# Two transformer layers: causal rotary attention and gated feed-forward, two sequences

A Trainium2 kernel in Tile, and a series of changes to it. Each change is traced through the code, then its result is given.

The kernel runs four phases, one per layer and sequence, and each phase walks 40 attention steps in which `scores` computes transposed score blocks on TensorE and ScalarE copies them into `s` tiles. Later stages mask each run's last step on GpSimd, find maxima on VectorE, subtract and exponentiate, add the blocks into `acc` on GpSimd, and six steps after `scores` multiply by `v` in `weighted` and form sums in `total`. Projections, feed-forward products and output products are queued in `Fill`, which issues them between attention steps by cost, through the three PSUM slots of `p_m`. `tc.manual_schedule()` leaves each engine's issue order to the code, and Tile adds the waits between engines and gives every SBUF and PSUM tile a slot at its first write. Results of attention and feed-forward are added into `x` on VectorE and stored through the `x_mid` DRAM tiles or `out`.

## The inputs

The reference program's inputs, by name, type and shape:

~~~text
L0_attn_X: float32 [2, 1024, 512]
L0_attn_Wq: float32 [512, 512]
L0_attn_Wk: float32 [512, 512]
L0_attn_Wv: float32 [512, 512]
L0_attn_Wo: float32 [512, 512]
L0_ffn_w_gate: float32 [2048, 512]
L0_ffn_w_up: float32 [2048, 512]
L0_ffn_w_down: float32 [512, 2048]
L1_attn_Wq: float32 [512, 512]
L1_attn_Wk: float32 [512, 512]
L1_attn_Wv: float32 [512, 512]
L1_attn_Wo: float32 [512, 512]
L1_ffn_gate_w: float32 [1408, 512]
L1_ffn_up_w: float32 [1408, 512]
L1_ffn_down_w: float32 [512, 1408]
L1_ffn_gate_s: float32 [1408]
L1_ffn_up_s: float32 [1408]
L1_ffn_down_s: float32 [512]
~~~

## The kernel

This version passes the check below.

~~~python
from contextlib import ExitStack
import numpy as np
import concourse.bass as bass
import concourse.tile as tile
from concourse import mybir
from concourse.bass import ts
from concourse.masks import make_identity
from concourse._compat import with_exitstack
F32 = mybir.dt.float32
AF = mybir.ActivationFunctionType
ALU = mybir.AluOpType
AX = mybir.AxisListType
PSUM = bass.MemoryType.PSUM
DRAM = bass.MemoryType.DRAM
P = 128
B, T, D, H = 2, 1024, 512, 16
DH = D // H
NT = B * T
TB = 512
QC = T // P
DC = D // P
HG = P // DH
NG = H // HG
QB = 256
NQB = T // QB
SQ = 32
NSQ = QB // SQ
EPS = 1e-5
SCALE = DH ** -0.5
MASKED = -(2.0 ** 100)
HIDDEN = (2048 // P, 1408 // P)
SLICE = 4
LAG = 6
SWAP = ([d ^ 1 for d in range(DH)], [(d + DH // 2) % DH for d in range(DH)])
@with_exitstack
def two_layers(ctx: ExitStack, tc: tile.TileContext, x_in, attn_w, ffn_w, ffn_s, rope, out):
    nc = tc.nc
    ctx.enter_context(tc.manual_schedule())
    def pool(name, bufs, space=None):
        return ctx.enter_context(tc.tile_pool(name=name, bufs=bufs, **({"space": space} if space else {})))
    const = pool("const", 1)
    xp = pool("xp", 1)
    wqk_p = pool("wqk", 1)
    wv_p = pool("wv", 1)
    wo_p = pool("wo", 2)
    tab_p = pool("tab", 1)
    wgu_p = pool("wgu", 2)
    wd_p = pool("wd", SLICE)
    hp = pool("hp", 2 * SLICE)
    qk_p = pool("qk", 2)
    op = pool("op", 2)
    tp = pool("tp", 2 * (LAG + 1))
    acc_p = pool("acc", 1)
    mb_p = pool("mb", 2)
    tmp = pool("tmp", 2)
    small = pool("small", 2)
    dram = pool("dram", 4, DRAM)
    xd = pool("xd", 1, DRAM)
    p_st = pool("p_st", 2, PSUM)
    p_av = pool("p_av", 1, PSUM)
    p_m = pool("p_m", 3, PSUM)
    ident = const.tile([P, P], F32, tag="ident", name="ident")
    make_identity(nc, ident)
    eps = const.tile([P, 1], F32, tag="eps", name="eps")
    nc.gpsimd.memset(eps, EPS)
    ones = const.tile([P, DH], F32, tag="ones", name="ones")
    nc.gpsimd.memset(ones, 1.0)
    gate_s, up_s, down_s = ffn_s
    gs = const.tile([P, gate_s.shape[1]], F32, tag="gs", name="gs")
    us = const.tile([P, up_s.shape[1]], F32, tag="us", name="us")
    ds_ = const.tile([P, D], F32, tag="ds", name="ds")
    phases = [(layer, b) for layer in range(2) for b in range(B)]
    x_mid = [xd.tile([P, D], F32, tag=f"xm{t}", name=f"xm{t}") for t in range(NT // P)]
    x, xnT, oT, qkT, v, tables = {}, {}, {}, {}, {}, {}
    def source(ph, t):
        layer, b = phases[ph]
        return x_in[ts(b * QC + t, P), :] if layer == 0 else x_mid[b * QC + t]
    stats, raw_x = {}, {}
    def load_raw(ph, t):
        if ph == 0:
            raw_x[ph, t] = x[ph, t]
            return
        raw_x[ph, t] = tmp.tile([P, D], F32, tag="xs", name=f"xr{ph}_{t}")
        nc.sync.dma_start(out=raw_x[ph, t], in_=source(ph, t))
    def ln_stats(ph, t):
        tb, q = divmod(t, 4)
        if q == 0:
            stats[ph, tb] = small.tile([P, 4, 2], F32, tag="mv", name=f"mv{ph}_{tb}")
        st = small.tile([P, 6], F32, tag="st", name=f"st{ph}_{t}")
        nc.vector.bn_stats(st, raw_x.pop((ph, t)))
        nc.vector.bn_aggr(stats[ph, tb][:, q, :], st)
        if q == 3:
            rstd = small.tile([P, 4], F32, tag="rstd", name=f"rstd{ph}_{tb}")
            nc.scalar.activation(rstd, stats[ph, tb][:, :, 1], AF.Sqrt, bias=eps)
            nc.vector.reciprocal(rstd, rstd)
            stats[ph, tb] = (stats[ph, tb], rstd)
    normed = {}
    def ln_scale(ph, t):
        tb, q = divmod(t, 4)
        mv, rstd = stats[ph, tb]
        s = raw_x.pop((ph, t))
        n = tmp.tile([P, D], F32, tag="xs", name=f"xn{t}") if ph == 0 else s
        nc.vector.tensor_scalar(n, s, mv[:, q, 0:1], rstd[:, q : q + 1], ALU.subtract, ALU.mult)
        normed[ph, t] = n
    def ln_transpose(ph, t):
        tb, q = divmod(t, 4)
        if q == 0:
            xnT[ph, tb] = xp.tile([P, DC, TB], F32, tag=f"xnT{tb}", name=f"xnT{ph}_{tb}")
        s = normed.pop((ph, t))
        tr = p_m.tile([P, DC, P], F32, tag="m", name=f"tr{ph}_{t}")
        for c in range(DC):
            nc.tensor.transpose(tr[:, c, :], s[:, ts(c, P)], ident)
        nc.scalar.copy(xnT[ph, tb][:, :, ts(q, P)], tr)
    def load_wqk(ph, g, which):
        layer, _ = phases[ph]
        w = wqk_p.tile([P, DC, P], F32, tag=f"w{which}", name=f"w{which}{ph}_{g}")
        src = attn_w[layer]["qk".index(which)]
        nc.sync.dma_start(out=w, in_=src[:, ts(g, P)].rearrange("(c p) e -> p c e", p=P))
        wqk[ph, g, which] = w
    wqk = {}
    def project_qk(ph, g, which, half):
        layer, b = phases[ph]
        name = f"{which}{ph}_{g}"
        if half == 0:
            qkT[ph, g, which] = (wqk[ph, g, which], qk_p.tile([P, T], F32, tag=which, name=f"{name}T"))
        w, dst = qkT[ph, g, which]
        cos, sin = tables[ph]
        ps = p_m.tile([P, TB], F32, tag="m", name=f"ps_{name}_{half}")
        for c in range(DC):
            nc.tensor.matmul(ps, w[:, c, :], xnT[ph, half][:, c, :], start=(c == 0), stop=(c == DC - 1))
        if half == 1 and (ph, g) != (len(phases) - 1, NG - 1):
            load_wqk(*((ph, g + 1) if g + 1 < NG else (ph + 1, 0)), which)
        raw = tmp.tile([P, TB], F32, tag="raw", name=f"raw_{name}_{half}", bufs=1)
        swapped = tmp.tile([P, TB], F32, tag="swapped", name=f"sw_{name}_{half}", bufs=1)
        nc.scalar.activation(raw, ps, AF.Copy, scale=SCALE if which == "q" else 1.0)
        nc.vector.stream_shuffle(swapped, raw, SWAP[layer])
        cols = ts(half, TB)
        nc.gpsimd.tensor_tensor(raw, raw, cos[:, cols], ALU.mult)
        nc.vector.tensor_tensor(swapped, swapped, sin[:, cols], ALU.mult)
        nc.gpsimd.tensor_tensor(dst[:, cols], raw, swapped, ALU.add)
        if (g, which, half) == (NG - 1, "q", 1) and ph + 1 < len(phases):
            load_tables(ph + 1)
    def load_tables(ph):
        layer, b = phases[ph]
        if b > 0:
            tables[ph] = tables[ph - 1]
            return
        ts_ = []
        for n, name in enumerate(("cos", "sin")):
            t = tab_p.tile([P, T], F32, tag=name, name=f"{name}{layer}")
            nc.sync.dma_start(out=t, in_=rope[layer, n])
            ts_.append(t)
        tables[ph] = ts_
    wv = {}
    def load_wv(ph):
        layer, _ = phases[ph]
        wv[ph] = wv_p.tile([P, DC, D], F32, tag="wv", name=f"wv{ph}")
        nc.sync.dma_start(out=wv[ph], in_=attn_w[layer][2].rearrange("(c p) e -> p c e", p=P))
    def project_v(ph, t):
        ps = p_m.tile([P, D], F32, tag="m", name=f"ps_v{ph}_{t}")
        for c in range(DC):
            nc.tensor.matmul(
                ps, xnT[ph, t // 4][:, c, ts(t % 4, P)], wv[ph][:, c, :], start=(c == 0), stop=(c == DC - 1)
            )
        v[ph, t] = xp.tile([P, D], F32, tag=f"v{t}", name=f"v{ph}_{t}")
        nc.scalar.copy(v[ph, t], ps)
        if t == QC - 1 and ph + 1 < len(phases):
            load_wv(ph + 1)
    parts = {}
    def load_x(ph, t):
        layer, b = phases[ph]
        x[ph, t] = xp.tile([P, D], F32, tag=f"x{t}", name=f"x{ph}_{t}")
        nc.sync.dma_start(out=x[ph, t], in_=source(ph, t))
        parts[ph, t] = -(-HIDDEN[layer] // SLICE) + NG
    def onto_x(ph, t, ps):
        layer, b = phases[ph]
        xt = x[ph, t]
        nc.vector.tensor_tensor(xt, ps, xt, ALU.add)
        parts[ph, t] -= 1
        if parts[ph, t] == 0:
            row = b * QC + t
            nc.sync.dma_start(out=x_mid[row] if layer == 0 else out[ts(row, P), :], in_=xt)
            if ph + 1 < len(phases):
                fill.at(now[0] + 1, 0.0, lambda: load_x(ph + 1, t))
    wo = {}
    def load_wo(ph, g):
        layer, _ = phases[ph]
        wo[ph, g] = wo_p.tile([P, D], F32, tag="wo", name=f"wo{ph}_{g}")
        nc.sync.dma_start(out=wo[ph, g], in_=attn_w[layer][3][ts(g, P), :])
    def output(ph, g, t):
        ps = p_m.tile([P, D], F32, tag="m", name=f"ps_o{ph}_{g}_{t}")
        nc.tensor.matmul(ps, oT[ph, g][:, ts(t, P)], wo[ph, g], start=True, stop=True)
        if t == 0 and (ph, g) != (len(phases) - 1, NG - 1):
            load_wo(*((ph, g + 1) if g + 1 < NG else (ph + 1, 0)))
        onto_x(ph, t, ps)
    hT, wd, wgu = {}, {}, {}
    hidden_order = [(ph, k) for ph, (layer, _) in enumerate(phases) for k in range(HIDDEN[layer])]
    def load_gu(ph, k):
        layer, _ = phases[ph]
        for name, src in zip("gu", ffn_w[layer]):
            w = wgu_p.tile([P, DC, P], F32, tag=f"w{name}", name=f"w{name}{ph}_{k}")
            nc.sync.dma_start(out=w, in_=src[:, ts(k, P)].rearrange("(c p) h -> p c h", p=P))
            wgu[ph, k, name] = w
    def hidden(ph, k, tb):
        layer, b = phases[ph]
        ps = {}
        def product(name):
            ps[name] = p_m.tile([P, TB], F32, tag="m", name=f"{name}{ph}_{k}_{tb}")
            for c in range(DC):
                nc.tensor.matmul(
                    ps[name], wgu[ph, k, name][:, c, :], xnT[ph, tb][:, c, :], start=(c == 0), stop=(c == DC - 1)
                )
        def gate():
            n = hidden_order.index((ph, k)) + 1
            if tb == 0:
                if 1 < n < len(hidden_order):
                    load_gu(*hidden_order[n])
                wd[ph, k] = wd_p.tile([P, D], F32, tag="wd", name=f"wd{ph}_{k}")
                nc.sync.dma_start(out=wd[ph, k], in_=ffn_w[layer][2][ts(k, P), :])
            product("g")
            sg = tmp.tile([P, TB], F32, tag="sg", name=f"sg{ph}_{k}_{tb}")
            nc.scalar.activation(sg, ps["g"], AF.Silu, scale=1.0 if layer == 0 else gs[:, k : k + 1])
            ps["sg"] = sg
        def up():
            if tb == 1 and layer == 1:
                nc.gpsimd.tensor_tensor(wd[ph, k], wd[ph, k], ds_, ALU.mult)
            product("u")
            h = hp.tile([P, TB], F32, tag="hT", name=f"hT{ph}_{k}_{tb}")
            if layer == 0:
                nc.vector.tensor_tensor(h, ps["u"], ps["sg"], ALU.mult)
            else:
                nc.vector.scalar_tensor_tensor(h, ps["u"], us[:, k : k + 1], ps["sg"], ALU.mult, ALU.mult)
            hT[ph, k, tb] = h
        return gate, up
    def down(ph, ks, t):
        ps = p_m.tile([P, D], F32, tag="m", name=f"d{ph}_{ks[0]}_{t}")
        for k in ks:
            nc.tensor.matmul(
                ps, hT[ph, k, t // 4][:, ts(t % 4, P)], wd[ph, k], start=(k == ks[0]), stop=(k == ks[-1])
            )
        onto_x(ph, t, ps)
    class Run:
        def __init__(self, ph, g, qb):
            self.ph, self.g, self.qb = ph, g, qb
            self.name = f"{ph}_{g}_{qb}"
            self.steps = qb + 1
            self.s, self.acc = {}, [None, None]
        def scores(self, n):
            qT, kT = qkT[self.ph, self.g, "q"][1], qkT[self.ph, self.g, "k"][1]
            last = n == self.steps - 1
            st = [p_st.tile([P, 2, 4, P], F32, tag="st", name=f"sc{self.name}_{n}_{h2}") for h2 in range(2)]
            for k in range(2):
                off = 1 if last and k == 1 else 0
                for j in range(HG):
                    rows = slice(j * DH, (j + 1) * DH)
                    nc.tensor.matmul(
                        st[j // 2][:, j % 2, 2 * k + off : 2 * k + 2, :],
                        kT[rows, ts(2 * n + k, P)],
                        qT[rows, self.qb * QB + off * P : (self.qb + 1) * QB],
                        start=True,
                        stop=True,
                    )
            if n == 0:
                self.rmax = small.tile([P, NQB, 2, 2, 2, NSQ], F32, tag="rmax", name=f"rmax{self.name}")
            for h2 in range(2):
                s = self.s[n, h2] = tp.tile([P, 2, 4, P], F32, tag="s", name=f"s{self.name}_{n}_{h2}")
                if last:
                    nc.scalar.copy(s[:, :, 0:2, :], st[h2][:, :, 0:2, :])
                    nc.scalar.copy(s[:, :, 3, :], st[h2][:, :, 3, :])
                else:
                    nc.scalar.copy(s, st[h2])
        def mask(self, n):
            for h2 in range(2):
                s = self.s[n, h2]
                nc.gpsimd.memset(s[:, :, 2, :], MASKED)
                for blk in (0, 3):
                    d = s[:, :, blk, :]
                    nc.gpsimd.affine_select(
                        out=d,
                        in_=d,
                        compare_op=ALU.is_ge,
                        fill=MASKED,
                        base=0,
                        pattern=[[0, 2], [1, P]],
                        channel_multiplier=-1,
                    )
        def blocks(self, n):
            for h2 in range(2):
                nc.vector.tensor_reduce(
                    self.rmax[:, n, h2].rearrange("p j k b -> p (j k b)"),
                    self.s[n, h2].rearrange("p j b q -> p (j b q)").rearrange("p (b s) -> p b s", s=SQ),
                    AX.X,
                    ALU.max,
                    apply_transpose=True,
                )
            if n == self.steps - 1:
                self.m1 = small.tile([P, 2, 2, NSQ], F32, tag="m1", name=f"m1_{self.name}")
                two = small.tile([P, NQB, 4, NSQ], F32, tag="two", name=f"two{self.name}")
                flat = self.rmax.rearrange("p n h j k b -> p n (h j) k b")
                nc.vector.tensor_tensor(
                    two[:, : self.steps], flat[:, : self.steps, :, 0, :], flat[:, : self.steps, :, 1, :], ALU.max
                )
                nc.vector.tensor_reduce(
                    self.m1.rearrange("p h j b -> p (h j b)"),
                    two[:, : self.steps].rearrange("p n h b -> p (h b) n"),
                    AX.X,
                    ALU.max,
                )
        def maxima(self):
            tr = p_m.tile([HG * NSQ, P], F32, tag="m", name=f"mtr{self.name}")
            nc.tensor.transpose(tr, self.m1.rearrange("p h j b -> p (h j b)"), ident)
            m2 = small.tile([HG * NSQ, SQ], F32, tag="m2", name=f"m2_{self.name}")
            nc.vector.tensor_reduce(m2, tr.rearrange("c (a p) -> c p a", p=SQ), AX.X, ALU.max)
            md = dram.tile([HG * NSQ, SQ], F32, tag="md", name=f"md{self.name}")
            nc.sync.dma_start(out=md, in_=m2)
            self.mb = mb_p.tile([P, HG, QB], F32, tag="mb", name=f"mb{self.name}")
            nc.sync.dma_start(
                out=self.mb.rearrange("p j q -> p (j q)"),
                in_=md.rearrange("c s -> (c s)").partition_broadcast(P),
            )
        def exps(self, n):
            for h2 in range(2):
                s = self.s[n, h2].rearrange("p j (k b) q -> p j k (b q)", k=2)
                m = self.mb[:, 2 * h2 : 2 * h2 + 2, :].unsqueeze(2).to_broadcast([P, 2, 2, QB])
                nc.vector.tensor_tensor(s, s, m, ALU.subtract)
                nc.scalar.activation(s, s, AF.Exp)
        def summed(self, n, h2):
            if n == 0:
                self.acc[h2] = self.s[0, h2]
                return
            first = self.acc[h2]
            if n == 1:
                self.acc[h2] = acc_p.tile([P, 2, 4, P], F32, tag=f"acc{h2}", name=f"acc{self.name}_{h2}")
            nc.gpsimd.tensor_tensor(self.acc[h2], first, self.s[n, h2], ALU.add)
        def weighted(self, n):
            if n == 0:
                self.av = p_av.tile([P, 2, QB], F32, tag="av", name=f"av{self.name}")
            last = n == self.steps - 1
            for k in range(2):
                off = 1 if last and k == 1 else 0
                for j in range(HG):
                    head = self.g * HG + j
                    nc.tensor.matmul(
                        self.av[j * DH : (j + 1) * DH, 0, off * P :],
                        v[self.ph, 2 * n + k][:, ts(head, DH)],
                        self.s[n, j // 2][:, j % 2, 2 * k + off : 2 * k + 2, :].rearrange("p b q -> p (b q)"),
                        start=(n == 0 and k == 0),
                        stop=(last and k == 1),
                    )
        def total(self):
            for k in range(2):
                for j in range(HG):
                    nc.tensor.matmul(
                        self.av[j * DH : (j + 1) * DH, 1, :],
                        ones,
                        self.acc[j // 2][:, j % 2, 2 * k : 2 * k + 2, :].rearrange("p b q -> p (b q)"),
                        start=(k == 0),
                        stop=(k == 1),
                    )
            self.s = self.acc = None
        def normalise(self):
            if self.qb == 0:
                oT[self.ph, self.g] = op.tile([P, T], F32, tag="oT", name=f"oT{self.ph}_{self.g}")
            sT = tmp.tile([P, NSQ, SQ], F32, tag="sT", name=f"sT{self.name}", bufs=1)
            nc.vector.transpose(sT.rearrange("p b s -> p (b s)"), self.av[:, 1, :])
            rec = small.tile([P, NSQ], F32, tag="rec", name=f"rec{self.name}")
            nc.vector.reciprocal(rec, sT[:, :, 0])
            rT = tmp.tile([P, NSQ, SQ], F32, tag="rT", name=f"rT{self.name}", bufs=1)
            nc.vector.transpose(rT, rec.unsqueeze(2).to_broadcast([P, NSQ, SQ]))
            nc.vector.tensor_tensor(
                oT[self.ph, self.g][:, ts(self.qb, QB)],
                self.av[:, 0, :],
                rT.rearrange("p b s -> p (b s)"),
                ALU.mult,
            )
    runs = [Run(ph, g, qb) for ph in range(len(phases)) for g in range(NG) for qb in range(NQB)]
    steps = [(r, n) for r in runs for n in range(r.steps)]
    per_group = NQB * (NQB + 1) // 2
    per_phase = NG * per_group
    done_at = [LAG + 1 + sum(range(1, t // 2 + 2)) for t in range(QC)]
    now = [0]
    class Fill:
        def __init__(self):
            self.timed, self.rest = [], []
        def at(self, step, cost, fn):
            self.timed.append((step, cost, fn))
        def add(self, cost, fn, step=0):
            self.rest.append((cost, fn, step))
        def run(self, step, share):
            while True:
                due = next((i for i, item in enumerate(self.timed) if item[0] <= step), None)
                if due is not None:
                    cost, fn = self.timed[due][1:]
                elif self.rest and self.rest[0][2] <= step:
                    cost, fn, _ = self.rest[0]
                else:
                    return
                if cost / 2 > share:
                    return
                if due is not None:
                    self.timed.pop(due)
                else:
                    self.rest.pop(0)
                fn()
                share -= cost
    fill = Fill()
    PROJ = 4.0
    marks = [0]
    def queue_phase(ph):
        layer, b = phases[ph]
        t0 = ph * per_phase
        nxt = ph + 1 if ph + 1 < len(phases) else None
        for g in range(NG):
            if g + 1 < NG:
                for n, (half, w) in enumerate((half, w) for half in range(2) for w in "kq"):
                    fill.at(t0 + g * per_group + 1 + n, PROJ, lambda g=g, w=w, half=half: project_qk(ph, g + 1, w, half))
            for t in range(QC):
                fill.at(t0 + g * per_group + done_at[t], 1.0, lambda g=g, t=t: output(ph, g, t))
        for t in range(QC):
            fill.at(t0 + (3 + t // 2 if ph else 0), PROJ, lambda t=t: project_v(ph, t))
        if nxt:
            for t in range(QC):
                fill.at(t0 + per_phase - 22 + t, 0.0, lambda t=t: load_raw(nxt, t))
                fill.at(t0 + per_phase - 21 + t, 0.0, lambda t=t: ln_stats(nxt, t))
        n = HIDDEN[layer]
        slices = [list(range(k0, min(n, k0 + SLICE))) for k0 in range(0, n, SLICE)]
        for ks in slices:
            parts_ = [part for k in ks for tb in range(2) for part in hidden(ph, k, tb)]
            if (ph, ks[0]) in started:
                parts_ = parts_[started[ph, ks[0]] :]
            work = [(PROJ, fn) for fn in parts_]
            downs = [
                (float(len(ks)), lambda ks=ks, t=t: down(ph, ks, t), t0 - per_phase + 3 * per_group + done_at[t])
                for t in range(QC)
            ]
            if ks is not slices[-1] or nxt is None:
                for item in work + downs:
                    fill.add(*item)
                continue
            for item in work[:-2]:
                fill.add(*item)
            late = work[-2:] + downs
            def raw(t):
                if t < QC:
                    load_raw(nxt, t)
            def scale(t):
                if t < QC:
                    ln_scale(nxt, t)
            fill.add(0.0, lambda: (raw(0), raw(1), scale(0)))
            for t in range(QC):
                def one(t=t):
                    scale(t + 1)
                    ln_transpose(nxt, t)
                    raw(t + 2)
                if t != 4:
                    fill.add(*late.pop(0))
                fill.add(0.7, one)
            for half in range(2):
                for w in "kq":
                    fill.add(PROJ, lambda w=w, half=half: project_qk(nxt, 0, w, half))
            fill.add(0.0, lambda: marks.append(nxt))
            for item in late:
                fill.add(*item)
    def left(ph):
        n = sum(c for s, c, _ in fill.timed if s < (ph + 1) * per_phase)
        for c, _, _ in fill.rest:
            n += c
        return n - (0.0 if ph + 1 == len(phases) or ph + 1 in marks else 8.0)
    started = {(0, 0): 2}
    for t in range(4):
        load_x(0, t)
    for w in "kq":
        load_wqk(0, 0, w)
    for t in range(4, QC):
        load_x(0, t)
    load_gu(0, 0)
    load_tables(0)
    load_wv(0)
    load_gu(0, 1)
    load_wo(0, 0)
    nc.sync.dma_start(out=gs, in_=gate_s)
    nc.sync.dma_start(out=us, in_=up_s)
    nc.sync.dma_start(out=ds_, in_=down_s.partition_broadcast(P))
    first = hidden(0, 0, 0)
    for tb in range(2):
        for t in range(4 * tb, 4 * tb + 4):
            load_raw(0, t)
            ln_stats(0, t)
        for t in range(4 * tb, 4 * tb + 4):
            load_raw(0, t)
            ln_scale(0, t)
            ln_transpose(0, t)
        for w in "kq":
            project_qk(0, 0, w, tb)
        if tb == 0:
            for part in first:
                part()
    total = len(steps)
    ended = None
    for i in range(total + LAG):
        ph = min(i // per_phase, len(phases) - 1)
        now[0] = i
        if i % per_phase == 0 and i < total:
            while ph not in marks:
                fill.run(i - 1, 1.0)
            queue_phase(ph)
        run, n = steps[i] if i < total else (None, 0)
        if run:
            run.scores(n)
        if ended:
            ended.normalise()
            ended = None
        if 0 < i <= total and steps[i - 1][1] == steps[i - 1][0].steps - 1:
            steps[i - 1][0].maxima()
        old, m = steps[i - LAG] if i >= LAG else (None, 0)
        if run and n == run.steps - 1:
            run.mask(n)
        if 0 <= i - LAG + 1 < total:
            r, k = steps[i - LAG + 1]
            r.exps(k)
            for h2 in range(2):
                r.summed(k, h2)
        if run:
            run.blocks(n)
        end = total + LAG if ph == len(phases) - 1 else (ph + 1) * per_phase
        fill.run(i, left(ph) / (end - i))
        if old:
            old.weighted(m)
            if m == old.steps - 1:
                old.total()
                ended = old
    ended.normalise()
    now[0] = total + LAG
    while fill.timed or fill.rest:
        fill.run(10**6, 1e3)
def rope_tables():
    pos = np.arange(T, dtype=np.float32)
    half = np.arange(DH // 2, dtype=np.float32)
    base = np.float32(10000.0)
    freq0 = np.power(base, np.float32(-2.0) * half / np.float32(DH))
    freq1 = np.float32(1.0) / np.power(base, half / np.float32(DH // 2))
    d = np.arange(P) % DH
    tables = []
    for freq, pair, first in ((freq0, d // 2, d % 2 == 0), (freq1, d % (DH // 2), d < DH // 2)):
        angles = (freq[pair][:, None] * pos[None, :]).astype(np.float32)
        sign = np.where(first, -1.0, 1.0).astype(np.float32)[:, None]
        tables.append(np.stack([np.cos(angles), np.sin(angles) * sign]))
    return np.ascontiguousarray(np.stack(tables), dtype=np.float32)
def kernel(**inputs):
    import concourse.bacc as bacc
    from concourse.bass_utils import run_bass_kernel_spmd
    a = {k: np.asarray(v) for k, v in inputs.items()}
    arrays = {"x": a["L0_attn_X"].reshape(NT, D), "rope": rope_tables()}
    for layer in range(2):
        for w in "qkvo":
            arrays[f"w{w}{layer}"] = a[f"L{layer}_attn_W{w}"].T
    for layer, form in enumerate(("L0_ffn_w_{}", "L1_ffn_{}_w")):
        for w in ("gate", "up", "down"):
            arrays[f"{w}{layer}"] = a[form.format(w)].T
    for w in ("gate", "up"):
        arrays[f"{w}_s"] = a[f"L1_ffn_{w}_s"].reshape(-1, P).T
    arrays["down_s"] = a["L1_ffn_down_s"]
    arrays = {f"in_{k}": np.ascontiguousarray(v) for k, v in arrays.items()}
    nc = bacc.Bacc("TRN2", target_bir_lowering=False, num_devices=1, dynamic_dma_scratch_size=1024)
    given = {
        k[3:]: nc.dram_tensor(k, v.shape, mybir.dt.from_np(v.dtype), kind="ExternalInput").ap()
        for k, v in arrays.items()
    }
    out = nc.dram_tensor("out", (NT, D), F32, kind="ExternalOutput").ap()
    with tile.TileContext(nc) as tc:
        two_layers(
            tc,
            given["x"],
            [[given[f"w{w}{layer}"] for w in "qkvo"] for layer in range(2)],
            [[given[f"{w}{layer}"] for w in ("gate", "up", "down")] for layer in range(2)],
            [given["gate_s"], given["up_s"], given["down_s"]],
            given["rope"],
            out,
        )
    r = run_bass_kernel_spmd(nc, [arrays], core_ids=[0])
    return r.results[0]["out"].reshape(B, T, D)
~~~

## The check

Each version is built for the chip and then run in the instruction-level simulator with its race detector on. The run must end, and the outputs must be finite and agree with the reference within bounds. A version can fail by a data race (a PSUM bank conflict among them), a semaphore race, a deadlock, NaN or inf, wrong values, a read of memory that it has not written, or a refusal by the build. The simulator fills memory that was never written with NaN and refuses most reads of bytes that still belong to an earlier tile. Tile gives a tile its slot at its first write; tiles of one tag take their slots in the order in which the code first writes them, while other ready work may be reordered; a deadlock over slots is found when the kernel is built.

## Change 1, to the kernel above

~~~diff
--- before.py
+++ after.py
@@ -420,8 +420,8 @@
             fill.at(t0 + (3 + t // 2 if ph else 0), PROJ, lambda t=t: project_v(ph, t))
         if nxt:
             for t in range(QC):
-                fill.at(t0 + per_phase - 22 + t, 0.0, lambda t=t: load_raw(nxt, t))
-                fill.at(t0 + per_phase - 21 + t, 0.0, lambda t=t: ln_stats(nxt, t))
+                fill.at(t0 + per_phase - 16 + t, 0.0, lambda t=t: load_raw(nxt, t))
+                fill.at(t0 + per_phase - 15 + t, 0.0, lambda t=t: ln_stats(nxt, t))
         n = HIDDEN[layer]
         slices = [list(range(k0, min(n, k0 + SLICE))) for k0 in range(0, n, SLICE)]
         for ks in slices:
~~~

The timed `load_raw` and `ln_stats` calls that prepare the next phase's layer-norm statistics are scheduled six steps later. Two things are to be checked: whether every `ln_stats` of a four-tile block, with its `rstd`, is issued before `ln_scale` unpacks `stats[ph, tb]`, and whether the `xs` slots and `raw_x` entries of the statistics pass stay clear of those that `raw` and `scale` use.

`ln_stats(nxt, t)` is now due at `t0 + 25 + t` with cost 0.0, and `Fill.run` serves due timed items before the rest list. The fourth call of a block issues the `Sqrt`, the `reciprocal` and the tuple, so block 0 is ready at `t0 + 28` and block 1 at `t0 + 32`. `scale(0)` stands in the rest list behind all but two parts of the last slice. In phase 0 the shares up to step 35 lie between 11.9 and 12.5, and 61.6 of rest cost follows it, which puts it at step 35. Phase 1 has the same rest cost behind it at shares near 13 and reaches it at the same point. In phase 2 it is followed by 53.6 at shares of ten, in the last five steps. Both tuples exist before any unpacking.

Each `ln_stats` pops its `raw_x` entry, the last at `t0 + 32`, so `raw(0)` starts with no entry left. `xs` has two slots. In the statistics pass, `load_raw(t + 1)` takes the second slot while `bn_stats` reads the first. Later `raw(0)` and `raw(1)` take both, scaling is in place, and `raw(t + 2)` follows `ln_transpose(nxt, t)`, the last reader. The slots turn over cleanly.

Verdict: it passes the check.

Result: the version passed the check.

## Change 2, on top of change 1

~~~diff
--- before.py
+++ after.py
@@ -377,7 +377,7 @@
     steps = [(r, n) for r in runs for n in range(r.steps)]
     per_group = NQB * (NQB + 1) // 2
     per_phase = NG * per_group
-    done_at = [LAG + 1 + sum(range(1, t // 2 + 2)) for t in range(QC)]
+    done_at = [LAG + 1 + sum(range(1, t // 2 + 2)) - 1 for t in range(QC)]
     now = [0]
     class Fill:
         def __init__(self):
@@ -513,15 +513,17 @@
         if 0 < i <= total and steps[i - 1][1] == steps[i - 1][0].steps - 1:
             steps[i - 1][0].maxima()
         old, m = steps[i - LAG] if i >= LAG else (None, 0)
+        if old:
+            old.summed(m, 0)
         if run and n == run.steps - 1:
             run.mask(n)
         if 0 <= i - LAG + 1 < total:
             r, k = steps[i - LAG + 1]
             r.exps(k)
-            for h2 in range(2):
-                r.summed(k, h2)
         if run:
             run.blocks(n)
+        if old:
+            old.summed(m, 1)
         end = total + LAG if ph == len(phases) - 1 else (ph + 1) * per_phase
         fill.run(i, left(ph) / (end - i))
         if old:
~~~

Each `summed` call moves one step later and is split around `mask`, `exps` and `blocks`, and every `done_at` entry drops by one. Two things are to be checked: whether `normalise` has written the columns of `oT` before `output` reads them, and whether the `s` slots that `scores` takes can be freed without waiting on a `summed` queued behind work that needs those slots.

Within a group `total` runs at steps 6, 8, 11 and 15, and `normalise` one step later, before `fill.run`. `done_at` is now 7, 9, 12, 16, so `output` comes after `normalise` in the same iteration, and tile `t` reads columns of run `t // 2`. Those columns are written.

The 14 `s` slots hold seven steps. At i = 10 steps 3 to 9 fill them, because step 3 serves as `acc` until the `n == 1` add. `summed(m, 0)` precedes `mask` and frees one slot for half 0. Half 1's add stands behind `mask` on GpSimd, and `mask` needs half 1's copy.

Half 0 of step 4, however, now lacks only `weighted`. Before it TensorE has the fill: `left(0)` is 373.6 over 30 steps, a share of 12.45. Outputs 2 and 3 went at step 9, so three `down` calls of cost 4.0 are issued, exactly the three `p_m` slots, and they read `hT` of earlier steps. `weighted` runs, its slot goes to the copy, and `mask` and the second add follow. The meeting recurs at the first step of each later group; due steps of outputs end in 7, 9, 2 and 6, so none falls there, and shares below 14 admit at most three products.

Verdict: it passes the check.

Result: the version passed the check.

## Change 3, on top of change 1

~~~diff
--- before.py
+++ after.py
@@ -513,6 +513,8 @@
         if 0 < i <= total and steps[i - 1][1] == steps[i - 1][0].steps - 1:
             steps[i - 1][0].maxima()
         old, m = steps[i - LAG] if i >= LAG else (None, 0)
+        if old:
+            old.summed(m, 0)
         if run and n == run.steps - 1:
             run.mask(n)
         if 0 <= i - LAG + 1 < total:
~~~

A call `old.summed(m, 0)` is added before `mask`, while the existing loop over `summed(k, h2)` stays. Two things are to be checked: whether each `s[n, 0]` enters `acc[0]` exactly once before `total` reads it, and whether every `acc0` tile that `summed` creates can get the tag's single slot while `first` is still to be read.

Step k is added by the loop at i = k + 5 and then again by `old.summed(m, 0)` at i = k + 6. For `n == 0` the second call only stores `self.s[0, 0]` again, before the loop reaches `n == 1`, so nothing changes. For `n >= 1` half 0 is added twice, while half 1 is added once. The sums of heads 0 and 1 would be wrong, but the build does not get that far.

Run (0, 0, 1) has steps 1 and 2. At i = 7 the loop calls `summed(1, 0)`, which creates the `acc0` tile and writes step 1 plus step 2 into it. At i = 8 `old` is step 2, so `summed(1, 0)` runs again. Now `first` is that `acc0` tile, and `n == 1` creates a second tile of tag `acc0`.

The tag has one slot, since `acc_p` has one buffer. The GpSimd add needs a slot for its output before it can issue. The slot is held by `first`, which cannot be released before this same add has read it, nor before its readers are done. The add waits on itself, and the kernel deadlocks.

Verdict: it deadlocks.

Result: the version deadlocked.

~~~text
DeadlockException: Deadlock detected!
Tile acc0_0_1_0_847 (needed by I-848, InstTensorTensor from kernel.py::334) is waiting for a slot of tag 'acc0' of pool 'acc' (bufs=1); all of that tag's slots are held by acc0_0_1_0_791.
If the tiles on a line above must be live at the same time, raise bufs= for their tag or give some of them another tag.
  line 572, in kernel: with tile.TileContext(nc) as tc:
~~~

## Change 4, to the kernel above

~~~diff
--- before.py
+++ after.py
@@ -513,15 +513,17 @@
         if 0 < i <= total and steps[i - 1][1] == steps[i - 1][0].steps - 1:
             steps[i - 1][0].maxima()
         old, m = steps[i - LAG] if i >= LAG else (None, 0)
+        if old:
+            old.summed(m, 0)
         if run and n == run.steps - 1:
             run.mask(n)
         if 0 <= i - LAG + 1 < total:
             r, k = steps[i - LAG + 1]
             r.exps(k)
-            for h2 in range(2):
-                r.summed(k, h2)
         if run:
             run.blocks(n)
+        if old:
+            old.summed(m, 1)
         end = total + LAG if ph == len(phases) - 1 else (ph + 1) * per_phase
         fill.run(i, left(ph) / (end - i))
         if old:
~~~

The two `summed` calls move from the step of `exps` to the step of `weighted`, with half 0 issued before `mask` and half 1 after `blocks`. Two things are to be checked: whether both halves of `acc` are complete when `total` reads them, and whether the last reader of each `s` slot that `scores` reuses can run without waiting on the `mask` of the new tile.

Both `summed(m, 0)` and `summed(m, 1)` are issued before `old.weighted(m)` and `old.total()` in the same iteration, so both halves of `acc` include the last step when `total` reads them. This place holds.

The 14 `s` slots hold seven steps. At i = 10 steps 3 to 9 hold all, since step 3 serves as `acc` until the `n == 1` add, now in this iteration. `summed(m, 0)` frees one slot for half 0 of step 10. Half 1's copy could take half 1 of step 3, but its add is on GpSimd behind `mask`, which needs that copy; the Trainium skill calls this queue strict FIFO.

Half 0 of step 4 lacks only `weighted`, behind the fill on TensorE. `left(0)` is 373.6 over 30 steps: a share of 12.45 admits outputs 2 and 3 and `down` for tiles 4, 5, 6. Three products take the `p_m` slots; tile 5 waits for `onto_x` on VectorE, queued behind `blocks`, which reads the masked half 1. Both exits return to the copy: a deadlock.

Verdict: it deadlocks.

Result: the version deadlocked.

~~~text
DeadlockException: Deadlock detected!
Tile s0_1_0_0_1_985 (needed by I-986, InstTensorCopy from kernel.py::268) is waiting for a slot of tag 's' of pool 'tp' (bufs=14); all of that tag's slots are held by s0_0_2_0_1_539, s0_0_2_1_0_591, s0_0_2_1_1_593, s0_0_2_2_0_641, s0_0_2_2_1_644, s0_0_3_0_0_703, s0_0_3_0_1_705, s0_0_3_1_0_775, s0_0_3_1_1_777, s0_0_3_2_0_839, s0_0_3_2_1_841, s0_0_3_3_0_907, s0_0_3_3_1_910, s0_1_0_0_0_982.
Tile d0_0_5_1036 (needed by I-1037, InstMatmult from kernel.py::238) is waiting for a slot of tag 'm' of pool 'p_m' (bufs=3); all of that tag's slots are held by d0_0_4_1030, ps_o0_0_2_1024, ps_o0_0_3_1027.
If the tiles on a line above must be live at the same time, raise bufs= for their tag or give some of them another tag.
  line 572, in kernel: with tile.TileContext(nc) as tc:
~~~

## Change 5, to the kernel above

~~~diff
--- before.py
+++ after.py
@@ -50,7 +50,7 @@
     qk_p = pool("qk", 2)
     op = pool("op", 2)
     tp = pool("tp", 2 * (LAG + 1))
-    acc_p = pool("acc", 1)
+    acc_p = pool("acc", 2)
     mb_p = pool("mb", 2)
     tmp = pool("tmp", 2)
     small = pool("small", 2)
~~~

The pool `acc_p` gets two buffers per tag instead of one, so that `acc0` and `acc1` each have two slots. Two things are to be checked: whether all SBUF pools together, with the added `acc` slots, still fit in a partition, and whether `total` reads the accumulator tile that its own run's `summed` calls wrote when consecutive runs alternate slots.

An `acc` slot is `[P, 2, 4, P]` in fp32, 4 KiB per partition. With two tags, two buffers make 16 KiB where one made 8 KiB. The other pools opened before `tmp` need, in KiB: `const` more than 2.7, `xp` 48, `wqk` 4, `wv` 8, `wo` 4, `tab` 8, `wgu` 8, `wd` 8, `hp` 16, `qk` 16, `op` 8, `tp` 56 and `mb` 8. That is 194.7, and 210.7 with `acc`.

`tmp` needs two slots each of `xs` and `sg` (8 KiB), one each of `raw` and `swapped` (4 KiB), and `sT` and `rT` (2 KiB), together 14 KiB. The sum is 224.7 KiB. The Trainium skill's SBUF page gives 224 KiB active per partition, and `dynamic_dma_scratch_size=1024` comes off that as well. `tmp` cannot be placed, before `small` is even considered.

The second place is in order: `self.acc` belongs to one `Run`, and `total` reads the tiles that this run's `summed` stored there, whichever slot they occupy. The refusal is one of space alone.

Verdict: the build refuses it.

Result: the version was refused by the build.

~~~text
ValueError: Not enough space for pool "tmp" with 14 kb per partition, max_allocated=0 in MemoryType.SB. There was 12.0625 kb per partition left
  Pool allocated at kernel.py:40
  line 571, in kernel: two_layers(
~~~
